# Token mixing layers, linear attention and top-two expert feed-forward

A Trainium2 kernel in raw Bass, and a series of changes to it. Each change is traced through the code, then its result is given.

The kernel runs raw engine programs for sp, pool, PE, ACT and DVE, ordered against one another by semaphores. Six mixing layers work on four groups of 512 tokens: PE transposes and multiplies into PSUM banks, ACT evacuates, DVE normalizes and pool forms the residual rows. Linear attention follows in key, value and query passes over 16 token tiles, each split into two windows of eight heads. In the query pass PE projects two windows ahead, DVE and ACT turn each window into features, and counts such as `qdd_done`, `qd_ok`, `qp_ok` and `qT_ok` hand the double buffers on; some counts start at 2 so that the first two windows pass. The last phase routes tokens to experts through `slots_x` and `slots_y` in DRAM and sums the results.

## The inputs

The reference program's inputs, by name, type and shape:

~~~text
x: int32 [1, 2048]
L0_tok_emb_table: float32 [8000, 256]
L0_tok_Wq: float32 [6, 8, 32, 256]
L0_tok_Wk: float32 [6, 8, 32, 256]
L0_tok_Wv: float32 [6, 8, 32, 256]
L0_tok_Wo: float32 [6, 256, 256]
L0_tok_ff_w1: float32 [6, 1024, 256]
L0_tok_ff_b1: float32 [6, 1024]
L0_tok_ff_w2: float32 [6, 256, 1024]
L0_tok_ff_b2: float32 [6, 256]
L0_tok_ln1_w: float32 [6, 256]
L0_tok_ln1_b: float32 [6, 256]
L0_tok_ln2_w: float32 [6, 256]
L0_tok_ln2_b: float32 [6, 256]
L0_attn_Wq: float32 [256, 1024]
L0_attn_Wk: float32 [256, 1024]
L0_attn_Wv: float32 [256, 1024]
L0_attn_Wo: float32 [1024, 256]
L0_attn_bo: float32 [256]
L0_attn_P: float32 [64, 64]
L0_ffn_sg: float32 [704, 256]
L0_ffn_su: float32 [704, 256]
L0_ffn_sd: float32 [256, 704]
L0_ffn_rg: float32 [7, 704, 256]
L0_ffn_ru: float32 [7, 704, 256]
L0_ffn_rd: float32 [7, 256, 704]
L0_ffn_wr: float32 [7, 256]
L0_ffn_rb: float32 [7]
~~~

## The kernel

This version passes the check below. Parts that the changes do not touch are left out, as marked.

~~~python
from contextlib import ExitStack
import numpy as np
import concourse.bass as bass
from concourse import mybir
F32 = mybir.dt.float32
I32 = mybir.dt.int32
U32 = mybir.dt.uint32
ALU = mybir.AluOpType
ACT = mybir.ActivationFunctionType
AX = mybir.AxisListType
RMAX = bass.bass_isa.ReduceOp.max
ds = bass.ds
P = 128
T = 2048
NT = T // P
D = 256
KD = D // P
NL = 6
F = 1024
FC = F // P
GT = 4
NG = NT // GT
GN = GT * P
V = 8000
H = 16
DH = 64
HD = H * DH
NP = H // 2
HALF = HD // 2
HH = H // 2
PW = P + 2
NE = 7
FI = 704
FIC = 6
U = 256
NR = 2 * T // U + NE
NS = T // U
NU = NR + NS
EW = KD * FI * 2 + FIC * D
COLV = FC + 4 * KD
LN_EPS = 1e-5
EPS = 1e-4
DN = DH ** -0.25
NB = 4
def build(nc, d, out):
    ctx = ExitStack()
    with ctx:
        def sem(name):
            return ctx.enter_context(nc.semaphore(name))
        def allocator(stack):
            return lambda name, shape, dt=F32: stack.enter_context(nc.sbuf_tensor(name, shape, dt))
        bank = [ctx.enter_context(nc.psum_tensor(f"bank{i}", [P, 512], F32)) for i in range(8)]
        slots_x = nc.dram_tensor("slots_x", (NU * U, D), F32, kind="Internal").ap()
        slots_y = nc.dram_tensor("slots_y", (NU * U, D), F32, kind="Internal").ap()
# ... lines 55 to 206 left out
        def alone(eng):
            eng.sem_inc(waited, 1)
        @block.sync
        def _(sp):
# ... lines 211 to 222 left out
            sp.dma_start(bp[:], d["bp"]).then_inc(aw_in, 16)
            with sp.Fori(0, NL - 1) as l:
                sp.wait_ge(mm_done, l + 1)
                sp.dma_start(mixw[:], d["mixw"][ds(l + 1, 1)].rearrange("o p a n -> (o p) a n")).then_inc(mix_in, 16)
                sp.wait_ge(h_done, l * (NG * FC) + NG * FC)
                sp.dma_start(w1T[:], d["w1T"][ds(l + 1, 1)].rearrange("o p a n -> (o p) a n")).then_inc(w1_in, 16)
                sp.wait_ge(z_done, l * (2 * NG) + 2 * NG)
                sp.dma_start(w2T[:], d["w2T"][ds(l + 1, 1)].rearrange("o p a n -> (o p) a n")).then_inc(w2_in, 16)
            def hnT_load(b, t):
                sp.dma_start(hnT[b][:].rearrange("p a n -> p (a n)"), hnT_all[:, ds(t * D, D)]).then_inc(hnT_in[b], 16)
            for step, (used, per) in enumerate([(None, 0), (kd_done, 2), (v_done, 2)]):
                for b in range(2):
                    if step == 0:
                        sp.wait_ge(ta2_ok, 2 * NG)
                    else:
                        sp.wait_ge(used, per * (NT - 1 + b))
                    hnT_load(b, b)
                now = [kd_done, v_done, qdd_done][step]
                with sp.Fori(1, NT // 2) as i:
                    for b in range(2):
                        sp.wait_ge(now, i * 4 + (2 * b - 2))
                        hnT_load(b, i * 2 + b)
            sp.wait_ge(h2_ok, NT)
            sp.dma_start(wrT[:], d["wrT"]).then_inc(rw_in, 16)
            sp.dma_start(rb[:], d["rb"].partition_broadcast(P)).then_inc(rw_in, 16)
            sp.wait_ge(slots_ok, 1)
            sp.wait_ge(zero_in, 16 * NR)
            def we_load(b, e):
                sp.dma_start(we[b][:], d["we"][ds(e, 1)].rearrange("o p n -> (o p) n")).then_inc(we_in[b], 16)
            def xs_load(b, u):
                sp.dma_start(xs[b][:], slots_x[ds(u * U, U), :].rearrange("(s p) n -> p s n", p=P)).then_inc(xs_in[b], 16)
            def expert(u):
                return sp.value_load(uei[0:1, ds(u, 1)], min_val=0, max_val=NE)
            def y_store(b, u):
                sp.wait_ge(ys_ok, u + 1)
                sp.dma_start(slots_y[ds(u * U, U), :].rearrange("(s p) n -> p s n", p=P), ys[b][:]).then_inc(y_out[b], 16)
            for b in range(2):
                we_load(b, expert(b))
            sp.wait_ge(lnb_ok[1], NT)
            sp.dma_start(slots_x[NR * U:NU * U, :].rearrange("(t p) n -> p t n", p=P),
                         hn[:].rearrange("p (t n) -> p t n", t=NT)).then_inc(shared_in, 16)
            sp.wait_ge(shared_in, 16)
            sp.wait_ge(scattered, 16 * 2 * NT)
            for b in range(2):
                xs_load(b, b)
            with sp.Fori(0, NU // 2 - 1) as i:
                for b in range(2):
                    sp.wait_ge(y_done, i * 2 + (b + 1))
# ... lines 271 to 280 left out
            def store_out(t):
                sp.wait_ge(yo_ok, t + 1)
                sp.dma_start(out[t * P:(t + 1) * P, :], yo[t % NB][:]).then_inc(o_out[t % NB], 16)
            for t in range(NT):
                b = t % NB
                if t >= NB:
                    sp.wait_ge(yo_ok, t - NB + 1)
                sp.dma_start(y3[b][:], slots_y[NR * U + t * P:NR * U + (t + 1) * P, :]).then_inc(y3_in[b], 16)
                if t >= 2:
                    store_out(t - 2)
# ... lines 291 to 295 left out
        def _(pool):
# ... lines 297 to 309 left out
            pool.wait_ge(vec_in, 48)
            pool.tensor_tensor(ln1row[:, 1, :], ln1row[:, 1, :], ln1row[:, 2, :], ALU.add).then_inc(rows_ok, 1)
            pool.wait_ge(rows_ok, 1)
            def residual(l, n, b):
                pool.wait_ge(an_ok, n + 1)
                alone(pool)
                pool.tensor_tensor(ares[b][:], an[b][:],
                                   ln1row[:, 0, ds(l * D, D)].unsqueeze(1).to_broadcast([P, GT, D]), ALU.mult)\
                    .then_inc(ares_half, 1)
                pool.wait_ge(ares_half, n + 1)
                alone(pool)
                pool.tensor_tensor(ares[b][:], ares[b][:],
                                   ln1row[:, 1, ds(l * D, D)].unsqueeze(1).to_broadcast([P, GT, D]), ALU.add)\
                    .then_inc(ares_ok, 1)
            with pool.Fori(0, NL - 1) as l:
                for u in range(NG):
                    residual(l, l * NG + u, u % 2)
            for u in range(NG):
                residual(NL - 1, (NL - 1) * NG + u, u % 2)
            for g in range(NG):
                hg = hres[:, g * GT * D:(g + 1) * GT * D].rearrange("p (t n) -> p t n", t=GT)
                pool.wait_ge(xn_ok, NL * NG + g + 1)
                pool.tensor_tensor(hg, xn[g][:], rowv[:, 0:1, :].to_broadcast([P, GT, D]), ALU.mult).then_inc(hres_half, 1)
                pool.wait_ge(hres_half, g + 1)
                pool.tensor_tensor(hg, hg, rowv[:, 1:2, :].to_broadcast([P, GT, D]), ALU.add).then_inc(hres_ok, 1)
            pool.memset(zero[:], 0.0).then_inc(kset, 1)
            for b in range(2):
                pool.memset(vx[b][:, :, P:PW], 1.0).then_inc(kset, 1)
            pool.wait_ge(kset, 1)
            for i in range(NR):
                pool.dma_start(slots_x[i * 2 * P:(i + 1) * 2 * P, :].rearrange("(s p) n -> p s n", p=P),
                               zero[:].rearrange("p (s n) -> p s n", s=2)).then_inc(zero_in, 16)
            pool.wait_ge(lnb_ok[0], NT)
            pool.tensor_tensor(hres[:].rearrange("p (t n) -> p t n", t=NT), hres[:].rearrange("p (t n) -> p t n", t=NT),
                               rowv[:, 2:3, :].to_broadcast([P, NT, D]), ALU.add).then_inc(bo_ok, 1)
            pool.wait_ge(mx_step, 1)
            pool.partition_all_reduce(mxa[:], mx1[:], P, RMAX).then_inc(mxa_ok, 1)
            pool.wait_ge(h2_ok, NT)
            pool.memset(ones[:], 1.0).then_inc(io_ok, 1)
            pool.iota(io8i[:], [[1, 8]], base=0, channel_multiplier=0).then_inc(io_ok, 1)
            pool.iota(ioui[:], [[1, NU]], base=0, channel_multiplier=0).then_inc(io_ok, 1)
            pool.wait_ge(io_ok, 1)
            pool.affine_select(out=tri[:], in_=ones[:], compare_op=ALU.is_gt, fill=0.0, base=0,
                               pattern=[[1, P]], channel_multiplier=-1).then_inc(io_ok, 1)
            pool.wait_ge(zero_in, 16 * NR)
            pool.wait_ge(slots_ok, 1)
            pool.wait_ge(lnb_ok[1], NT)
            for k in range(2):
                for t in range(NT):
                    pool.indirect_dma_start(out=slots_x, out_offset=bass.IndirectOffsetOnAxis(
# ... lines 360 to 372 left out
        def _(pe):
            def mm_mix(l):
                pe.wait_ge(mix_in, l * 16 + 16)
                for ic in range(KD):
                    for jc in range(KD):
                        mm = pe.matmul(bank[0][:, ic * D:(ic + 1) * D], mixw[:, jc, ic * P:(ic + 1) * P],
                                       mixw[:, KD + jc, :], start=(jc == 0), stop=(jc == KD - 1))
                mm.then_inc(mm_done, 1)
            def turn_x(n, g):
                pe.wait_ge(xn_ok, n + 1)
                for c in range(KD):
                    for t in range(GT):
                        mm = pe.transpose(bank[c][:, t * P:(t + 1) * P], xn[g][:, t, c * P:(c + 1) * P], ident[:])
                mm.then_inc(tx_done, 1)
            def turn_a(n, b):
                pe.wait_ge(an_ok, n + 1)
                for c in range(KD):
                    for t in range(GT):
                        mm = pe.transpose(bank[c][:, t * P:(t + 1) * P], an[b][:, t, c * P:(c + 1) * P], ident[:])
                mm.then_inc(ta_done, 1)
            def mix(n):
                pe.wait_ge(xt_ok, n + 1)
                for t in range(GT):
                    for kc in range(KD):
                        mm = pe.matmul(bank[2 + t // 2][:, (t % 2) * D:(t % 2 + 1) * D], xT[:, kc, t * P:(t + 1) * P],
                                       mixT[:, kc, :], start=(kc == 0), stop=(kc == KD - 1))
                    if t % 2:
                        mm.then_inc(s_done, 1)
            def widen(l, n, first_waits=True):
                pe.wait_ge(w1_in, l * 16 + 16)
                pe.wait_ge(at_ok, n + 1)
                for c in range(FC):
                    if c >= 2:
                        pe.wait_ge(h_evac, n * FC + (c - 1))
                    for kc in range(KD):
                        mm = pe.matmul(bank[4 + c % 2][:], w1T[:, kc, c * P:(c + 1) * P], aT[:, kc, :],
                                       start=(kc == 0), stop=(kc == KD - 1))
                    mm.then_inc(h_done, 1)
            def narrow(l, n, half):
                if half == 0:
                    pe.wait_ge(w2_in, l * 16 + 16)
                    pe.wait_ge(h_evac, n * FC + FC)
                    pe.wait_ge(s2_ok, n * 2)
                for t in (2 * half, 2 * half + 1):
                    for c in range(FC):
                        mm = pe.matmul(bank[6 + half][:, (t % 2) * D:(t % 2 + 1) * D], hT[:, c, t * P:(t + 1) * P],
                                       w2T[:, c, :], start=(c == 0), stop=(c == FC - 1))
                mm.then_inc(z_done, 1)
            def group(l, u, last):
                n = l * NG + u
                ahead2 = not last or u + 2 < NG
# ... lines 424 to 479 left out
            def project(b, dst, w, hf, done):
                for kc in range(KD):
                    mm = pe.matmul(bank[dst][:], hnT[b][:, kc, :], w[:, kc, hf * HALF:(hf + 1) * HALF],
                                   start=(kc == 0), stop=(kc == KD - 1))
                mm.then_inc(done, 1)
# ... lines 485 to 504 left out
            with pe.Fori(0, NT // 2) as i:
# ... lines 506 to 510 left out
                for b in range(2):
                    pe.wait_ge(kp_ok, i * 2 + (b + 1))
                    pe.wait_ge(vx_ok, i * 4 + (2 * b + 4))
                    for p in range(NP):
                        mm = pe.matmul(bank[cbank[p // 3]][:, (p % 3) * PW:(p % 3 + 1) * PW], kp[b][:, p * P:(p + 1) * P],
                                       vx[b][:, p, :], start=False, stop=False, skip_group_check=True)
                    mm.then_inc(ctx_done, 1)
            pe.wait_ge(ctxs_ok, 12)
# ... lines 519 to 521 left out
            for p in range(NP):
                mm = pe.matmul(bank[3 + p // 4][:, (p % 4) * P:(p % 4 + 1) * P], kcb[:, p, :], ident[:], start=True, stop=True)
            mm.then_inc(kc_done, 1)
            pe.wait_ge(ct_ok, 2)
            for p in range(NP):
                mm = pe.matmul(bank[(5 + p // 2) % 8][:, (p % 2) * D:(p % 2 + 1) * D], ctxT[:, p, :], wo[:, p, :],
                               start=True, stop=True)
            mm.then_inc(c_done, 1)
            pe.wait_ge(c_ok, 4)
            pe.wait_ge(kc_ok, 2)
            def query(i, j):
                b, hf, w = j // 2 % 2, j % 2, i * 4 + j
                if hf == 0:
                    pe.wait_ge(hnT_in[b], i * 16 + 16 * (NT + 1 + j // 4))
                pe.wait_ge(qsq_ok, w + 1)
                project(b, 2 * hf, wqkv[:, 0], hf, q_done)
                pe.wait_ge(qd_ok, w + 1)
                project(b, 2 * hf + 1, wp[:, 0], hf, qdd_done)
            def attend(i, j, first, more):
                b, hf, w = j // 2, j % 2, i * 4 + j
                pe.wait_ge(qp_ok, w + 3)
                for p in range(4):
                    mm = pe.transpose(bank[4 + hf][:, p * P:(p + 1) * P], qp[hf][:, p * P:(p + 1) * P], ident[:])
                mm.then_inc(tq_done, 1)
                if more:
                    query(i, j + 2)
                pe.wait_ge(qT_ok, w + 1)
                if hf == 0:
                    if not first:
                        pe.wait_ge(h2_ok, i * 2 + (b - 1))
                for p in range(4):
                    mm = pe.matmul(bank[6 + b][:, 0:D], qT[hf][:, p, :], cmat[:, hf * 4 + p, :],
                                   start=(hf == 0 and p == 0), stop=(hf == 1 and p == 3))
                if hf == 1:
                    mm.then_inc(o_done, 1)
            query(0, 0)
            query(0, 1)
            for j in range(4):
                attend(0, j, True, True)
            with pe.Fori(1, NT // 2 - 1) as i:
                for j in range(4):
                    attend(i, j, False, True)
            for j in range(4):
                attend(NT // 2 - 1, j, False, j < 2)
            pe.wait_ge(qsq_ok, 2 * NT + 2)
            pe.wait_ge(qd_ok, 2 * NT + 2)
            pe.wait_ge(rw_in, 32)
            def turn_r(t):
                pe.wait_ge(lnb_ok[1], t + 1)
                for c in range(KD):
                    mm = pe.transpose(bank[t % 2][:, c * P:(c + 1) * P], hn[:, t * D + c * P:t * D + (c + 1) * P], ident[:])
                mm.then_inc(rt_done, 1)
            turn_r(0)
            for t in range(NT):
                if t + 1 < NT:
                    turn_r(t + 1)
# ... lines 578 to 584 left out
            hv = hots[:].rearrange("p t e -> p (t e)")
            pe.matmul(bank[3][:, 0:P], tri[:], hv, start=True, stop=True)
            pe.matmul(bank[3][:, P:2 * P], ones[:], hv, start=True, stop=True).then_inc(cnt_done, 1)
            wg = [w[:, 0:KD * FI].rearrange("p (k n) -> p k n", k=KD) for w in we]
            wu = [w[:, KD * FI:2 * KD * FI].rearrange("p (k n) -> p k n", k=KD) for w in we]
            wd = [w[:, 2 * KD * FI:EW].rearrange("p (c n) -> p c n", c=FIC) for w in we]
            def turn_slots(b, loads):
                pe.wait_ge(xs_in[b], loads)
                for kc in range(KD):
                    for s in range(2):
                        mm = pe.transpose(bank[b][:, kc * U + s * P:kc * U + (s + 1) * P], xs[b][:, s, kc * P:(kc + 1) * P],
                                          ident[:])
                mm.then_inc(tu_done, 1)
# ... lines 598 to 610 left out
            def down(i, b):
                u = i * 2 + b
                pe.wait_ge(hx_ok, i * (2 * FIC) + (b * FIC + FIC + 4))
                pe.wait_ge(ys_ok, u)
                for s in range(2):
                    for c in range(FIC):
                        m = min(P, FI - c * P)
                        mm = pe.matmul(bank[6 + b][:, s * D:(s + 1) * D], hx[0:m, c, s * P:(s + 1) * P], wd[b][0:m, c, :],
                                       start=(c == 0), stop=(c == FIC - 1))
                mm.then_inc(y_done, 1)
# ... lines 621 to 629 left out
        def _(act):
            def widened(l, n):
                for c in range(FC):
                    act.wait_ge(h_done, n * FC + (c + 1))
                    alone(act)
                    act.activation(hT[:, c, :], bank[4 + c % 2][:], ACT.Relu, bias=colv[:, ds(l * COLV + c, 1)])\
                        .then_inc(h_evac, 1)
            def turned(done, n, dst, l, at, ok):
                act.wait_ge(done, n + 1)
                alone(act)
                for c in range(KD):
                    ins = act.activation(dst[:, c, :], bank[c][:], ACT.Identity,
                                         scale=colv[:, ds(l * COLV + (at + c), 1)],
                                         bias=colv[:, ds(l * COLV + (at + KD + c), 1)])
                ins.then_inc(ok, 1)
            def root(step, n, i, std):
                act.wait_ge(step, n * 3 + 2)
                act.activation(sd[i][:], mv[i][:, :, 1], ACT.Sqrt, bias=eps_t[:, 0:1]).then_inc(std, 1)
            def group(l, u, last):
                n = l * NG + u
                ahead2 = not last or u + 2 < NG
                ahead1 = not last or u + 1 < NG
                widened(l, n)
                if ahead2:
                    turned(tx_done, n + 2, xT, l if u < 2 else l + 1, FC + 2 * KD, xt_ok)
                if ahead1:
                    turned(ta_done, n + 1, aT, l if u < 3 else l + 1, FC, at_ok)
                root(ln2_step, n, 1, std2)
                if ahead2:
                    root(ln1_step, n + 2, 0, std1)
# ... lines 660 to 671 left out
            def root_all(i):
                act.wait_ge(lnb_step[i], 3 * NG)
                act.activation(lnsd[:], lnmv[:].rearrange("p (t k) -> p t k", k=2)[:, :, 1], ACT.Sqrt,
                               bias=eps_t[:, 0:1]).then_inc(lnb_std[i], 1)
# ... lines 676 to 678 left out
            for w in range(2):
                for ic in range(KD):
                    for hf in range(2):
                        act.wait_ge(wp_done, i + 1)
                        act.activation(wp[:, w, ic, hf * HALF:(hf + 1) * HALF], bank[i % 4][:], ACT.Copy, scale=DN)\
                            .then_inc(wp_ok, 1)
                        i += 1
            for i in range(2 * NG):
                act.wait_ge(ta2_done, i + 1)
                act.activation(hnT_all[:, i * 512:(i + 1) * 512], bank[4 + i % 4][:], ACT.Copy).then_inc(ta2_ok, 1)
            act.sem_inc(sq_ok, 2)
            with act.Fori(0, NT // 2) as i:
                for j in range(4):
                    act.wait_ge(k_done, i * 4 + (j + 1))
                    act.wait_ge(dg_ok, i * 4 + (j + 1))
                    act.activation(sq[j % 2][:], bank[2 * (j % 2)][:], ACT.Square, scale=0.25).then_inc(sq_ok, 1)
            act.sem_inc(vx_ok, 2)
            act.wait_ge(nmx_ok, 1)
            act.wait_ge(kset, 3)
            with act.Fori(0, NT // 2) as i:
                for b in range(2):
                    act.wait_ge(ctx_done, i * 2 + (b + 1))
                    alone(act)
                    act.activation(kp[b][:], ddk[:, ds(i * (2 * HD) + b * HD, HD)], ACT.Exp, bias=nmx[:, 0:1])\
                        .then_inc(ke_ok, 1)
                    for hf in range(2):
                        act.wait_ge(v_done, i * 4 + (2 * b + hf + 1))
                        act.activation(vx[b][:, 4 * hf:4 * hf + 4, 0:P], bank[4 + hf][:].rearrange("p (a n) -> p a n", a=4),
                                       ACT.Copy).then_inc(vx_ok, 1)
            act.wait_ge(ct_done, 1)
            for k in range(2):
                act.activation(ctxT[:, 4 * k:4 * k + 4, :].rearrange("p a n -> p (a n)"), bank[1 + k][:], ACT.Copy)\
                    .then_inc(ct_ok, 1)
            act.wait_ge(c_done, 1)
            for k in range(4):
                act.activation(cmat[:, 2 * k:2 * k + 2, :].rearrange("p a n -> p (a n)"), bank[(5 + k) % 8][:], ACT.Copy)\
                    .then_inc(c_ok, 1)
            def q_square(w1, hf):
                act.wait_ge(q_done, w1)
                act.activation(qsq[hf][:], bank[2 * hf][:], ACT.Square, scale=0.25).then_inc(qsq_ok, 1)
            def q_exp(i, j, more):
                w, hf = i * 4 + j, j % 2
                act.wait_ge(qd_ok, w + 3)
                act.wait_ge(qp_ok, w + 1)
                act.activation(qe[hf][:], qd[hf][:], ACT.Exp).then_inc(qe_ok, 1)
                if more:
                    q_square(w + 2, 1 - hf)
                act.wait_ge(tq_done, w + 3)
                act.activation(qT[hf][:].rearrange("p a n -> p (a n)"), bank[4 + hf][:], ACT.Copy).then_inc(qT_ok, 1)
            act.sem_inc(qsq_ok, 2)
            q_square(1, 0)
            with act.Fori(0, NT // 2 - 1) as i:
                for j in range(4):
                    q_exp(i, j, True)
            for j in range(4):
                q_exp(NT // 2 - 1, j, j < 3)
            root_all(1)
            for t in range(NT):
                act.wait_ge(rt_done, t + 1)
                act.activation(rT[t % 2][:].rearrange("p a n -> p (a n)"), bank[t % 2][:, 0:D], ACT.Copy).then_inc(rT_ok, 1)
            act.wait_ge(rt_step, 3)
            act.activation(pr[:], pr[:], ACT.Exp).then_inc(pe_exp, 1)
            def turned_slots(i, b):
                act.wait_ge(tu_done, i * 2 + (b + 1))
                act.activation(xsT[:].rearrange("p a n -> p (a n)"), bank[b % 2][:], ACT.Copy).then_inc(xsT_ok, 1)
            def gates(i, b):
                for c in range(FIC):
                    m = min(P, FI - c * P)
                    act.wait_ge(gu_done, i * (2 * FIC) + (b * FIC + c + 1))
                    act.wait_ge(hx_ok, i * (2 * FIC) + (b * FIC + c + 3))
                    act.activation(sg[c % 2][0:m, :], bank[2 + (FIC * b + c) % 4][0:m, 0:U], ACT.Silu).then_inc(sg_ok, 1)
            def outputs(i, b):
                u = i * 2 + b
                act.wait_ge(y_done, u + 1)
                if isinstance(i, int):
                    act.wait_ge(y_out[b], 16 * i)
                else:
                    act.wait_ge(y_out[b], i * 16)
                act.activation(ys[b][:].rearrange("p a n -> p (a n)"), bank[6 + b][:], ACT.Copy).then_inc(ys_ok, 1)
            turned_slots(0, 0)
            with act.Fori(0, NU // 2) as i:
                for b in range(2):
                    gates(i, b)
# ... lines 762 to 766 left out
        def _(dve):
# ... lines 768 to 771 left out
            dve.wait_ge(ids_step, 2)
            dve.tensor_tensor(idf[:], idf[:], neg[:], ALU.add).then_inc(ids_step, 1)
            dve.wait_ge(ids_step, 3)
            dve.tensor_scalar(idu[:], idf[:], 0.0, float(V - 1), ALU.max, ALU.min).then_inc(ids_step, 1)
            def embed(g):
                dve.wait_ge(gathered[g], 16 * GT)
                dve.tensor_copy(xn[g][:].rearrange("p a n -> p (a n)"), hn[:, g * GT * D:(g + 1) * GT * D]).then_inc(xn_ok, 1)
            def mixed(l):
                dve.wait_ge(mm_done, l + 1)
                dve.tensor_tensor(mixT[:].rearrange("p a n -> p (a n)"), bank[0][:], eye2[:].rearrange("p a n -> p (a n)"),
                                  ALU.add).then_inc(mix_ok, 1)
            def norm(n, i, src, step, std, dst, ok):
                for t in range(GT):
                    ins = dve.bn_stats(stat[i][:, t, :], src(t))
                ins.then_inc(step, 1)
                dve.wait_ge(step, n * 3 + 1)
                alone(dve)
                for t in range(GT):
                    ins = dve.bn_aggr(mv[i][:, t, :], stat[i][:, t, :])
                ins.then_inc(step, 1)
                dve.wait_ge(std, n + 1)
                dve.reciprocal(rs[i][:], sd[i][:]).then_inc(step, 1)
                dve.wait_ge(step, n * 3 + 3)
                for t in range(GT):
                    ins = dve.tensor_scalar(dst[:, t, :], src(t), mv[i][:, t, 0:1], rs[i][:, t:t + 1], ALU.subtract, ALU.mult)
                ins.then_inc(ok, 1)
            def norm1(n, b):
                dve.wait_ge(s_done, n * 2 + 2)
                norm(n, 0, lambda t: bank[2 + t // 2][:, (t % 2) * D:(t % 2 + 1) * D], ln1_step, std1, an[b], an_ok)
            def norm2(n, u):
                dve.wait_ge(xn_ok, n + NG)
                dve.wait_ge(ares_ok, n + 1)
                for half in range(2):
                    dve.wait_ge(z_done, n * 2 + (half + 1))
                    dve.tensor_tensor(s2[:, 2 * half:2 * half + 2, :].rearrange("p a n -> p (a n)"), bank[6 + half][:],
                                      ares[u % 2][:, 2 * half:2 * half + 2, :].rearrange("p a n -> p (a n)"), ALU.add)\
                        .then_inc(s2_ok, 1)
                dve.wait_ge(s2_ok, n * 2 + 2)
                norm(n, 1, lambda t: s2[:, t, :], ln2_step, std2, xn[u], xn_ok)
            def group(l, u, last):
                n = l * NG + u
                if u == 2 and not last:
                    mixed(l + 1)
                norm2(n, u)
                if not last or u + 2 < NG:
                    norm1(n + 2, u % 2)
            dve.wait_ge(cst_ok, 3)
# ... lines 819 to 821 left out
            norm1(0, 0)
            norm1(1, 1)
            with dve.Fori(0, NL - 1) as l:
                for u in range(NG):
                    group(l, u, False)
            for u in range(NG):
                group(NL - 1, u, True)
            def norm_all(k):
                with dve.Fori(0, NG) as g:
                    if k == 0:
                        dve.wait_ge(hres_ok, g + 1)
                    else:
                        dve.wait_ge(h2_ok, g * GT + GT)
                    for t in range(GT):
                        ins = dve.bn_stats(lnst[:, t, :], hres[:, ds(g * (GT * D) + t * D, D)])
                    ins.then_inc(lnb_step[k], 1)
                    dve.wait_ge(lnb_step[k], g * 3 + 1)
                    alone(dve)
                    for t in range(GT):
                        ins = dve.bn_aggr(lnm4[:, 2 * t:2 * t + 2], lnst[:, t, :])
                    ins.then_inc(lnb_step[k], 1)
                    dve.wait_ge(lnb_step[k], g * 3 + 2)
                    dve.tensor_copy(lnmv[:, ds(g * (2 * GT), 2 * GT)], lnm4[:]).then_inc(lnb_step[k], 1)
                dve.wait_ge(lnb_std[k], 1)
                dve.reciprocal(lnrs[:], lnsd[:]).then_inc(lnb_step[k], 1)
                dve.wait_ge(lnb_step[k], 3 * NG + 1)
                with dve.Fori(0, NT) as t:
                    dve.tensor_scalar(hn[:, ds(t * D, D)], hres[:, ds(t * D, D)], lnmv[:, ds(t * 2, 1)], lnrs[:, ds(t, 1)],
                                      ALU.subtract, ALU.mult).then_inc(lnb_ok[k], 1)
            norm_all(0)
            def heads(ap):
                return ap.rearrange("p (h n) -> p h n", n=DH)
            def spread(ap):
                return ap.unsqueeze(2).to_broadcast([P, HH, DH])
            dve.sem_inc(dg_ok, 2)
            dve.sem_inc(ddk_ok, 2)
            with dve.Fori(0, NT // 2) as i:
                for j in range(4):
                    hf = j % 2
                    dve.wait_ge(kd_done, i * 4 + (j + 1))
                    dve.tensor_reduce(mxk[:, ds(i * 4 + j, 1)], bank[2 * hf + 1][:], AX.X, ALU.max)
                    dve.wait_ge(sq_ok, i * 4 + (j + 3))
                    dve.tensor_reduce(dg[hf][:], heads(sq[hf][:]), AX.X, ALU.add).then_inc(dg_ok, 1)
                    dve.wait_ge(dg_ok, i * 4 + (j + 3))
                    dve.tensor_tensor(heads(ddk[:, ds(i * (4 * HALF) + j * HALF, HALF)]), heads(bank[2 * hf + 1][:]),
                                      spread(dg[hf][:]), ALU.subtract).then_inc(ddk_ok, 1)
            dve.wait_ge(ddk_ok, 2 * NT + 2)
            dve.tensor_reduce(mx1[:], mxk[:], AX.X, ALU.max).then_inc(mx_step, 1)
            dve.wait_ge(mxa_ok, 1)
            dve.tensor_scalar(nmx[:], mxa[:], -1.0, None, ALU.mult).then_inc(nmx_ok, 1)
            with dve.Fori(0, NT // 2) as i:
                for b in range(2):
                    dve.wait_ge(ke_ok, i * 2 + (b + 1))
                    dve.tensor_scalar(kp[b][:], kp[b][:], EPS, None, ALU.add).then_inc(kp_ok, 1)
            dve.wait_ge(ctx_done, NT + 2)
            dve.memset(ctxs[:], 0.0).then_inc(ctxs_ok, 1)
            dve.wait_ge(ctxs_ok, 1)
            for c, (bk, np_) in enumerate([(6, 3), (7, 3), (0, 2)]):
                src = bank[bk][:, 0:np_ * PW].rearrange("p (a n) -> p a n", n=PW)
                for k in range(2):
                    r = slice(k * DH, (k + 1) * DH)
                    dve.tensor_copy(ctxs[r, 3 * c:3 * c + np_, r], src[r, :, r]).then_inc(ctxs_ok, 1)
                dve.tensor_copy(kcol[:, 3 * c:3 * c + np_], src[:, :, P]).then_inc(ctxs_ok, 1)
            dve.wait_ge(ctxs_ok, 10)
            for k in range(2):
                dve.tensor_copy(kcb[:, 4 * k:4 * k + 4, :], kcol[:, 4 * k:4 * k + 4].unsqueeze(2).to_broadcast([P, 4, P]))\
                    .then_inc(ctxs_ok, 1)
            dve.wait_ge(kc_done, 1)
            for k in range(2):
                dve.tensor_copy(kcum[:, k * HALF:(k + 1) * HALF], bank[3 + k][:]).then_inc(kc_ok, 1)
            def exponents(w, hf):
                src = bank[2 * hf + 1]
                dve.wait_ge(qdd_done, w + 1)
                dve.tensor_reduce(qs[:, 0, :], heads(src[:]), AX.X, ALU.max)
                dve.wait_ge(qsq_ok, w + 3)
                dve.tensor_reduce(qs[:, 1, :], heads(qsq[hf][:]), AX.X, ALU.add).then_inc(aq_step, 1)
                dve.wait_ge(aq_step, w * 2 + 1)
                dve.tensor_tensor(qs[:, 2, :], qs[:, 0, :], qs[:, 1, :], ALU.add).then_inc(aq_step, 1)
                dve.wait_ge(aq_step, w * 2 + 2)
                dve.tensor_tensor(heads(qd[hf][:]), heads(src[:]), spread(qs[:, 2, :]), ALU.subtract).then_inc(qd_ok, 1)
            def features(w, hf):
                dve.wait_ge(qe_ok, w + 1)
                dve.scalar_tensor_tensor(out=qt[:], in0=qe[hf][:], scalar=EPS, in1=kcum[:, hf * HALF:(hf + 1) * HALF],
                                         op0=ALU.add, op1=ALU.mult).then_inc(bq_step, 1)
                dve.wait_ge(bq_step, w * 3 + 1)
                dve.tensor_reduce(qr[:, 0, :], heads(qt[:]), AX.X, ALU.add).then_inc(bq_step, 1)
                dve.wait_ge(bq_step, w * 3 + 2)
                dve.reciprocal(qr[:, 1, :], qr[:, 0, :]).then_inc(bq_step, 1)
                dve.wait_ge(bq_step, w * 3 + 3)
                dve.wait_ge(tq_done, w + 1)
                dve.scalar_tensor_tensor(out=heads(qp[hf][:]), in0=heads(qe[hf][:]), scalar=EPS, in1=spread(qr[:, 1, :]),
                                         op0=ALU.add, op1=ALU.mult).then_inc(qp_ok, 1)
            def residual(t, b):
                dve.wait_ge(o_done, t + 1)
                dve.tensor_tensor(hres[:, ds(t * D, D)], bank[6 + b][:, 0:D], hres[:, ds(t * D, D)], ALU.add).then_inc(h2_ok, 1)
            def pair(i, first, last):
                for j in range(4):
                    w = i * 4 + j
                    if not (last and j == 3):
                        exponents(w + 1, (j + 1) % 2)
                    features(w, j % 2)
                    if j == 0 and not first:
                        residual(i * 2 - 1, 1)
                    if j == 2:
                        residual(i * 2, 0)
            dve.sem_inc(qd_ok, 2)
            dve.sem_inc(qp_ok, 2)
            dve.wait_ge(bo_ok, 1)
            exponents(0, 0)
            pair(0, True, False)
            with dve.Fori(1, NT // 2 - 1) as i:
                pair(i, False, False)
            pair(NT // 2 - 1, False, True)
            residual(NT - 1, 1)
            norm_all(1)
            count = [0]
            def step(ins):
                count[0] += 1
                ins.then_inc(rt_step, 1)
                dve.wait_ge(rt_step, count[0])
            def over_experts(ap):
                return ap.unsqueeze(2).to_broadcast([P, NT, 8])
            dve.wait_ge(rw_in, 32)
            dve.wait_ge(l_done, 1)
            step(dve.tensor_tensor(lg[:], bank[2][:, 0:NT * 8].rearrange("p (t e) -> p t e", e=8),
                                   rb[:].unsqueeze(1).to_broadcast([P, NT, 8]), ALU.add))
            step(dve.tensor_reduce(rsm[:, 0, :], lg[:], AX.X, ALU.max))
            step(dve.tensor_tensor(pr[:], lg[:], over_experts(rsm[:, 0, :]), ALU.subtract))
            dve.wait_ge(pe_exp, 1)
            step(dve.tensor_reduce(rsm[:, 1, :], pr[:], AX.X, ALU.add))
            step(dve.reciprocal(rsm[:, 2, :], rsm[:, 1, :]))
            step(dve.tensor_tensor(pr[:], pr[:], over_experts(rsm[:, 2, :]), ALU.mult))
# ... lines 954 to 958 left out
            step(ins)
            step(dve.tensor_tensor(rsm[:, 0, :], top[:, :, 0], top[:, :, 1], ALU.add))
            step(dve.reciprocal(rsm[:, 1, :], rsm[:, 0, :]))
            for k in range(2):
# ... lines 963 to 968 left out
            for k in range(2):
                step(dve.tensor_tensor(hot[k][:], io8[:].unsqueeze(1).to_broadcast([P, NT, 8]), over_experts(idxf[:, k, :]),
                                       ALU.is_equal))
            dve.tensor_tensor(hots[:], hot[0][:], hot[1][:], ALU.add).then_inc(hots_ok, 1)
            step(dve.memset(tot[:, 0, :], 0.0))
            step(dve.memset(off[:], 0.0))
# ... lines 975 to 996 left out
            def unit(i, b):
                for c in range(FIC):
                    m = min(P, FI - c * P)
                    dve.wait_ge(sg_ok, i * (2 * FIC) + (b * FIC + c + 1))
                    dve.tensor_tensor(hx[0:m, c, :], bank[2 + (FIC * b + c) % 4][0:m, U:2 * U], sg[c % 2][0:m, :], ALU.mult)\
                        .then_inc(hx_ok, 1)
# ... lines 1003 to 1007 left out
            for t in range(NT):
# ... lines 1009 to 1013 left out
                dve.scalar_tensor_tensor(out=yo[b][:], in0=y1[b][:], scalar=wsc[:, 0, t:t + 1],
                                         in1=hres[:, t * D:(t + 1) * D], op0=ALU.mult, op1=ALU.add).then_inc(f_step, 1)
                dve.wait_ge(f_step, 2 * t + 1)
                dve.wait_ge(y2_in[b], n)
                dve.scalar_tensor_tensor(out=yo[b][:], in0=y2[b][:], scalar=wsc[:, 1, t:t + 1], in1=yo[b][:],
                                         op0=ALU.mult, op1=ALU.add).then_inc(f_step, 1)
                dve.wait_ge(f_step, 2 * t + 2)
                dve.wait_ge(y3_in[b], n)
                dve.tensor_tensor(yo[b][:], yo[b][:], y3[b][:], ALU.add).then_inc(yo_ok, 1)
def kernel(**inputs):
    import concourse.bacc as bacc
    from concourse.bass_utils import run_bass_kernel_spmd
    a = {k: np.asarray(v) for k, v in inputs.items()}
    def chunks(w, n):
        lead = w.shape[:-2]
        return np.moveaxis(w.reshape(*lead, n, P, w.shape[-1]), -3, -2)
# ... lines 1030 to 1063 left out
    d = {k: nc.dram_tensor(f"in_{k}", v.shape, mybir.dt.from_np(v.dtype), kind="ExternalInput").ap()
         for k, v in arrays.items()}
    out = nc.dram_tensor("out", (T, D), F32, kind="ExternalOutput").ap()
# ... lines 1067 to 1070 left out
~~~

## The check

Each version is built for the chip and then run in the instruction-level simulator with its race detector on. The run must end, and the outputs must be finite and agree with the reference within bounds. A version can fail by a data race (a PSUM bank conflict among them), a semaphore race, a deadlock, NaN or inf, wrong values, a read of memory that it has not written, or a refusal by the build. The simulator fills memory that was never written with NaN and refuses most reads of bytes that still belong to an earlier tile.

## Change 1, to the kernel above

~~~diff
--- before.py
+++ after.py
@@ -713,25 +713,33 @@
             for k in range(4):
                 act.activation(cmat[:, 2 * k:2 * k + 2, :].rearrange("p a n -> p (a n)"), bank[(5 + k) % 8][:], ACT.Copy)\
                     .then_inc(c_ok, 1)
-            def q_square(w1, hf):
-                act.wait_ge(q_done, w1)
-                act.activation(qsq[hf][:], bank[2 * hf][:], ACT.Square, scale=0.25).then_inc(qsq_ok, 1)
-            def q_exp(i, j, more):
-                w, hf = i * 4 + j, j % 2
-                act.wait_ge(qd_ok, w + 3)
-                act.wait_ge(qp_ok, w + 1)
-                act.activation(qe[hf][:], qd[hf][:], ACT.Exp).then_inc(qe_ok, 1)
-                if more:
-                    q_square(w + 2, 1 - hf)
-                act.wait_ge(tq_done, w + 3)
-                act.activation(qT[hf][:].rearrange("p a n -> p (a n)"), bank[4 + hf][:], ACT.Copy).then_inc(qT_ok, 1)
+            def q_turned(i, j):
+                act.wait_ge(tq_done, i * 4 + (j + 3))
+                act.activation(qT[j % 2][:].rearrange("p a n -> p (a n)"), bank[4 + j % 2][:], ACT.Copy).then_inc(qT_ok, 1)
+            def q_square(i, j):
+                act.wait_ge(q_done, i * 4 + (j + 1))
+                act.activation(qsq[j % 2][:], bank[2 * (j % 2)][:], ACT.Square, scale=0.25).then_inc(qsq_ok, 1)
+            def q_exp(i, j):
+                act.wait_ge(qd_ok, i * 4 + (j + 3))
+                act.wait_ge(qp_ok, i * 4 + (j + 1))
+                act.activation(qe[j % 2][:], qd[j % 2][:], ACT.Exp).then_inc(qe_ok, 1)
             act.sem_inc(qsq_ok, 2)
-            q_square(1, 0)
-            with act.Fori(0, NT // 2 - 1) as i:
+            for j in range(4):
+                if j == 3:
+                    q_turned(0, 0)
+                q_square(0, j)
+                if j >= 1:
+                    q_exp(0, j - 1)
+            with act.Fori(1, NT // 2) as i:
                 for j in range(4):
-                    q_exp(i, j, True)
-            for j in range(4):
-                q_exp(NT // 2 - 1, j, j < 3)
+                    q_turned(i, j - 3)
+                    q_square(i, j)
+                    q_exp(i, j - 1)
+            last = NT // 2 - 1
+            q_turned(last, 1)
+            q_exp(last, 3)
+            q_turned(last, 2)
+            q_turned(last, 3)
             root_all(1)
             for t in range(NT):
                 act.wait_ge(rt_done, t + 1)
~~~

The change splits ACT's `q_exp` into `q_turned`, `q_square` and `q_exp`, and issues them with `q_turned` three windows and `q_exp` one window behind `q_square`. Two things are to be checked: whether each `q_square` overwrites `qsq` only after `exponents` has read the window two earlier, and whether the `qT_ok` that `attend` awaits is always reachable with `q_turned` issued later.

Call windows w = 4i + j. On ACT the calls run `q_turned` for w - 3, `q_square` for w, `q_exp` for w - 1. Before `q_square` of w stands the previous step's `q_exp` of w - 2, which waits for `qd_ok` at w + 1. With the 2 from `dve.sem_inc(qd_ok, 2)` that means w - 1 finished `exponents`, windows 0 to w - 2. Each raises `qd_ok` after its reduce of `qsq`, so the buffer is free when `q_square` rewrites it.

`attend` of w waits for `qT_ok` at w + 1, from `q_turned` of w. ACT must first finish `q_square` of w + 2 and `q_exp` of w + 1, where there are such windows. The first needs `query` of w + 2, which `attend` issues ahead of its `qT_ok` wait. The second needs `exponents` of w + 1, which DVE runs before `features` of w, already awaited through `qp_ok`. The transposes raise `tq_done` earlier still. That `qp_ok` in turn needs `q_exp` of w, now behind `q_square` of w + 1, whose `query` PE issued in the prologue or in `attend` of w - 1.

The totals close: `q_turned` 1 + 28 + 3, `q_square` 4 + 28, `q_exp` 3 + 28 + 1, 32 each. Every wait is reachable and both `qsq` buffers are guarded; ACT's waits on `tq_done`, `q_done`, `qd_ok` and `qp_ok` keep their counts for each window.

Verdict: it passes the check.

Result: the version passed the check.

## Change 2, to the kernel above

~~~diff
--- before.py
+++ after.py
@@ -246,7 +246,6 @@
             sp.dma_start(wrT[:], d["wrT"]).then_inc(rw_in, 16)
             sp.dma_start(rb[:], d["rb"].partition_broadcast(P)).then_inc(rw_in, 16)
             sp.wait_ge(slots_ok, 1)
-            sp.wait_ge(zero_in, 16 * NR)
             def we_load(b, e):
                 sp.dma_start(we[b][:], d["we"][ds(e, 1)].rearrange("o p n -> (o p) n")).then_inc(we_in[b], 16)
             def xs_load(b, u):
@@ -544,7 +543,7 @@
                     mm = pe.transpose(bank[4 + hf][:, p * P:(p + 1) * P], qp[hf][:, p * P:(p + 1) * P], ident[:])
                 mm.then_inc(tq_done, 1)
                 if more:
-                    query(i, j + 2)
+                    query(i, j + 1)
                 pe.wait_ge(qT_ok, w + 1)
                 if hf == 0:
                     if not first:
@@ -555,14 +554,13 @@
                 if hf == 1:
                     mm.then_inc(o_done, 1)
             query(0, 0)
-            query(0, 1)
             for j in range(4):
                 attend(0, j, True, True)
             with pe.Fori(1, NT // 2 - 1) as i:
                 for j in range(4):
                     attend(i, j, False, True)
             for j in range(4):
-                attend(NT // 2 - 1, j, False, j < 2)
+                attend(NT // 2 - 1, j, False, j < 3)
             pe.wait_ge(qsq_ok, 2 * NT + 2)
             pe.wait_ge(qd_ok, 2 * NT + 2)
             pe.wait_ge(rw_in, 32)
@@ -799,7 +797,6 @@
                 dve.wait_ge(s_done, n * 2 + 2)
                 norm(n, 0, lambda t: bank[2 + t // 2][:, (t % 2) * D:(t % 2 + 1) * D], ln1_step, std1, an[b], an_ok)
             def norm2(n, u):
-                dve.wait_ge(xn_ok, n + NG)
                 dve.wait_ge(ares_ok, n + 1)
                 for half in range(2):
                     dve.wait_ge(z_done, n * 2 + (half + 1))
~~~

The change drops sp's `zero_in` wait and the `xn_ok` wait in `norm2`, and makes `attend` query one window ahead, with prologue and tail adjusted. Two things are to be checked: whether the remaining waits order the zeroing DMAs before anything on sp that depends on them, and whether the `qdd_done` that `exponents(w + 1)` awaits can arrive before `features(w)` raises `qp_ok`.

Pool zeroes rows below `NR * U`; sp's shared store writes rows from `NR * U` up. `xs_load` stands behind `sp.wait_ge(scattered, 16 * 2 * NT)`, and pool keeps `pool.wait_ge(zero_in, 16 * NR)` ahead of its scatters. Through `slots_x` the order holds.

`attend(0, 0)` waits for `qp_ok` 3 before `query(0, 1)`; DVE's `exponents(1, 1)` waits for that query's `qdd_done` 2 ahead of `features(0, 0)`, which gives the 3. That circle is a fault, but DVE runs every `norm2` before this phase.

In the last layer, `norm2(22, 2)` ends with four `tensor_scalar` reads of `s2`, raising `xn_ok` to 27. No `norm1` follows, since `u + 2 < NG` is false. `norm2(23, 3)` writes `s2` after `ares_ok` 24 and `z_done` 47. The first rests on `norm1(23, 1)`, before those reads; the second on `s2_ok` 46, the adds, and through ACT's `h_evac` on `ln2_step` 68, the `bn_aggr` calls, all before the reads. The dropped wait, `n + NG` = 27, was what covered the reads, so the write to `s2` races them. The Trainium skill's VectorE page measures a read-after-write on one engine as unsafe and reports no such write-after-read; the check's rule is what breaks.

Verdict: it fails with a data race.

Result: the version failed with a data race.

~~~text
RaceCondition: Single-core race (core 0)
WRITE(s2) without proper synchronization with prior op READ(s2) which is DVE instruction #668, but this WRITE is only synchronized with DVE instructions through #667.
Prior Instruction I-3728 : DVE TensorScalarPtr wait:S[ln2_step]>=69 out=[dt.float32@xn2_set:[[1024, 128], [1, 256]]] in=[dt.float32@s2_set:[[1024, 128], [1, 256]], dt.float32@mv1_set:[[8, 128], [1, 1]], dt.float32@rs1_set:[[4, 128], [1, 1]]] op0=AluOpType.subtract reverse0=False op1=AluOpType.mult reverse1=False apply_transpose=False is_tensor_scalar_addr=False is_scalar_tensor_tensor=False is_tensor_tensor_scan=False negate_second_output=False 
[cut]
~~~

## Change 3, on top of change 1

~~~diff
--- before.py
+++ after.py
@@ -242,7 +242,7 @@
                     for b in range(2):
                         sp.wait_ge(now, i * 4 + (2 * b - 2))
                         hnT_load(b, i * 2 + b)
-            sp.wait_ge(h2_ok, NT)
+            sp.wait_ge(h2_ok, NT + 2)
             sp.dma_start(wrT[:], d["wrT"]).then_inc(rw_in, 16)
             sp.dma_start(rb[:], d["rb"].partition_broadcast(P)).then_inc(rw_in, 16)
             sp.wait_ge(slots_ok, 1)
@@ -344,7 +344,7 @@
                                rowv[:, 2:3, :].to_broadcast([P, NT, D]), ALU.add).then_inc(bo_ok, 1)
             pool.wait_ge(mx_step, 1)
             pool.partition_all_reduce(mxa[:], mx1[:], P, RMAX).then_inc(mxa_ok, 1)
-            pool.wait_ge(h2_ok, NT)
+            pool.wait_ge(h2_ok, NT + 2)
             pool.memset(ones[:], 1.0).then_inc(io_ok, 1)
             pool.iota(io8i[:], [[1, 8]], base=0, channel_multiplier=0).then_inc(io_ok, 1)
             pool.iota(ioui[:], [[1, NU]], base=0, channel_multiplier=0).then_inc(io_ok, 1)
@@ -537,32 +537,38 @@
                 project(b, 2 * hf, wqkv[:, 0], hf, q_done)
                 pe.wait_ge(qd_ok, w + 1)
                 project(b, 2 * hf + 1, wp[:, 0], hf, qdd_done)
-            def attend(i, j, first, more):
-                b, hf, w = j // 2, j % 2, i * 4 + j
-                pe.wait_ge(qp_ok, w + 3)
+            def turn_features(i, j):
+                hf = j % 2
+                pe.wait_ge(qp_ok, i * 4 + (j + 3))
                 for p in range(4):
                     mm = pe.transpose(bank[4 + hf][:, p * P:(p + 1) * P], qp[hf][:, p * P:(p + 1) * P], ident[:])
                 mm.then_inc(tq_done, 1)
-                if more:
-                    query(i, j + 2)
-                pe.wait_ge(qT_ok, w + 1)
+            def attended(i, j):
+                b, hf = j // 2 % 2, j % 2
+                pe.wait_ge(qT_ok, i * 4 + (j + 1))
                 if hf == 0:
-                    if not first:
-                        pe.wait_ge(h2_ok, i * 2 + (b - 1))
+                    pe.wait_ge(h2_ok, i * 2 + (j // 2 + 1))
                 for p in range(4):
                     mm = pe.matmul(bank[6 + b][:, 0:D], qT[hf][:, p, :], cmat[:, hf * 4 + p, :],
                                    start=(hf == 0 and p == 0), stop=(hf == 1 and p == 3))
                 if hf == 1:
                     mm.then_inc(o_done, 1)
-            query(0, 0)
-            query(0, 1)
             for j in range(4):
-                attend(0, j, True, True)
-            with pe.Fori(1, NT // 2 - 1) as i:
+                query(0, j)
+                if j == 3:
+                    attended(0, 0)
+                if j >= 2:
+                    turn_features(0, j - 2)
+            with pe.Fori(1, NT // 2) as i:
                 for j in range(4):
-                    attend(i, j, False, True)
-            for j in range(4):
-                attend(NT // 2 - 1, j, False, j < 2)
+                    query(i, j)
+                    attended(i, j - 3)
+                    turn_features(i, j - 2)
+            last = NT // 2 - 1
+            for j in (4, 5, 6):
+                attended(last, j - 3)
+                if j < 6:
+                    turn_features(last, j - 2)
             pe.wait_ge(qsq_ok, 2 * NT + 2)
             pe.wait_ge(qd_ok, 2 * NT + 2)
             pe.wait_ge(rw_in, 32)
~~~

The change splits PE's `attend` into `turn_features` and `attended`, issues them behind `query`, and raises the `h2_ok` thresholds on sp, pool and PE. Two things are to be checked: whether the increments of `h2_ok` in this version reach each new threshold, from `attended(0, 0)` up to `NT + 2`, and whether `turn_features` rewrites `bank[4 + hf]` only after ACT's `q_turned` has read it.

The printed increments of `h2_ok` are those of `residual` on DVE, 16 in all from a start of 0. `attended(i, j)` waits, when `hf == 0`, for `i * 2 + (j // 2 + 1)`: tile t waits for t + 1, the residual of tile t itself. `attended(0, 0)` needs 1. DVE passes `features` of windows 0 to 2 and stops in `residual(0, 0)` on `o_done` at 1. That increment belongs to `attended` of window 1, the `hf == 1` half, which PE issues only after `attended(0, 0)`. PE waits for DVE's residual and the residual waits for PE. ACT stops too: its next `q_turned` needs the transposes of window 1, also behind `attended(0, 0)`.

`turn_features` of window w follows `attended` of w - 1, which waits for `qT_ok` at w. So `q_turned` has read window w - 2 from `bank[4 + hf]` before it is rewritten, and this place holds.

The `NT + 2` = 18 on sp and pool is a second fault, above the 16 increments that exist. PE has already stopped in the first tile, with `h2_ok` at 0.

Verdict: it deadlocks.

Result: the version deadlocked.

~~~text
DeadlockException: Deadlock detected!
simulate(): machine quiescent with 44 timeline(s) still parked — deadlock:
  core 0 I-1899: parked on DeviceAcquire { device: Engine { engine: PE, component: WAIT_STAGE }, role: OTHER, parts: DeviceParts { mask: 65535, mode: 0 } }
  core 0 I-1899: parked on SemWait { wait: SyncWait { sync_type: semaphore, id: 181, ant_name: Some("h2_ok"), wait_mode: sem_ge_imm, wait_value: Some(1), wait_reg: None }, receive_overhead_ns: 29 }
  core 0 I-1900: parked on DeviceAcquire { device: Engine { engine: PE, component: WAIT_STAGE }, role: OTHER, parts: DeviceParts { mask: 65535, mode: 0 } }
  core 0 I-1901: parked on DeviceAcquire { device: Engine { engine: PE, component: WAIT_STAGE }, role: OTHER, parts: DeviceParts { mask: 65535, mode: 0 } }
[cut]
~~~
